# A change to a kernel

A Trainium2 kernel in raw Bass. Each change is traced through the code before it is run; then its result is given, and at the end why.

## The inputs

The reference program's inputs, by name, type and shape:

~~~text
x: float32 [128, 64, 256]
cond_2048: float32 [128, 512]
L0_cond_W_in: float32 [1024, 256]
L0_cond_W_conv: float32 [512, 1, 4]
L0_cond_b_conv: float32 [512]
L0_cond_ln_g: float32 [512]
L0_cond_ln_b: float32 [512]
L0_cond_W_xproj: float32 [48, 512]
L0_cond_W_dt: float32 [16, 16]
L0_cond_b_dt: float32 [16]
L0_cond_A_log: float32 [16]
L0_cond_D: float32 [512]
L0_cond_W_out: float32 [256, 512]
L1_cond_q_weight: float32 [256, 256]
L1_cond_k_weight: float32 [256, 256]
L1_cond_v_weight: float32 [256, 256]
L1_cond_w_weight: float32 [256, 256]
L1_cond_u_weight: float32 [256, 256]
~~~

## The kernel

This version passes the check below. Parts that the changes do not touch are left out, as marked.

~~~python
from contextlib import ExitStack
import concourse.bass as bass
from concourse import mybir
F32 = mybir.dt.float32
BF16 = mybir.dt.bfloat16
ALU = mybir.AluOpType
ACT = mybir.ActivationFunctionType
AX_X = mybir.AxisListType.X
ds = bass.ds
def mamba_attention_kernel(nc, x, cond, W_in, W_conv, b_conv, ln_g, ln_b, W_xproj, W_dt, b_dt, A_log, D,
                           W_out, q_w, k_w, v_w, w_w, u_w, out):
    B, S, DM = x.shape
    DI = W_conv.shape[0]
    DS = A_log.shape[0]
    TAPS = W_conv.shape[2]
    P = 128
    TOK = 2 * S
    PAIRS = 8
    TPP = B // 2 // PAIRS
    MC = DI // P
    KC = DM // P
# ... lines 22 to 27 left out
    PARTS = 3
    NPROJ = 3 * DS
# ... lines 30 to 33 left out
    with ctx:
        def sb(name, shape, dt=F32):
            return ctx.enter_context(nc.sbuf_tensor(name, shape, dt))
# ... lines 37 to 45 left out
        ident = sb("ident", [P, P])
# ... lines 47 to 52 left out
        WinT = sb("WinT", [P, KC, 2 * DI])
# ... lines 54 to 59 left out
        conv_w = sb("conv_w", [P, MC, TAPS])
# ... lines 61 to 75 left out
        st_dt = sb("st_dt", [DS, DI])
        sq_l1 = stage[:, 0:2560].rearrange("p (w k o) -> p w k o", w=5, k=KC)
        sq_cond = stage[:, 2560:3072].rearrange("p (m b) -> p m b", m=MC)
        a_x = sb("a_x", [P, DM])
# ... lines 80 to 88 stand in the diff
        a_mv = sb("a_mv", [P, 2])
        a_ve = sb("a_ve", [P, 1])
        a_nmu = sb("a_nmu", [P, 1])
        a_nb = sb("a_nb", [P, 1])
        a_rs = sb("a_rs", [P, 1])
        a_z = sb("a_z", [P, DI])
        a_xg = sb("a_xg", [P, DI])
        a_xn = sb("a_xn", [P, DI])
        a_r1 = sb("a_r1", [P, DI])
        a_parts = sb("a_parts", [P, PARTS, DI], BF16)
        a_ss = sb("a_ss", [P, 1])
        a_nrm = sb("a_nrm", [P, 2])
        a_xnT = sb("a_xnT", [P, MC, TOK])
        a_dx = sb("a_dx", [P, DI])
        a_bc = sb("a_bc", [P, P])
        a_bcT = sb("a_bcT", [NPROJ, TOK])
# ... lines 105 to 126 left out
        c_xT = sb("c_xT", [P, KC, TOK])
        c_th = sb("c_th", [P, DI])
        c_sg = sb("c_sg", [P, DI])
        c_yd = sb("c_yd", [P, DI])
        c_yg = sb("c_yg", [P, DI])
        c_ygT = sb("c_ygT", [P, MC, TOK])
        c_x1 = sb("c_x1", [P, DM])
        c_kept = sb("c_kept", [P, DM])
        c_xm = sb("c_xm", [P, DM])
# ... lines 136 to 141 left out
        c_z = sb("c_z", [P, DM])
        c_zT = sb("c_zT", [P, KC, TOK])
# ... lines 144 to 158 left out
        ps_x = [[pb(f"ps_x_{r}_{h}") for h in range(2)] for r in range(2)]
        ps_y = pb("ps_y")
# ... lines 161 to 168 stand in the diff
            c_mv c_nmu c_ve c_rs c_nb c_z c_zTp c_zT c_qv c_q c_vs c_k c_kbd c_vd c_vTp c_vbd c_sc
            c_mx c_sub c_e c_pTp c_pT c_pv c_rc c_o c_oTp c_oT c_fin c_f c_f2 c_out c_st c_keep b_seen a_st_dx""".split()
        s = {n: sem(n) for n in names}
# ... lines 172 to 182 stand in the diff
        def give_head_start(eng, name):
            for item in head_start[name].split():
                which, count = item.split(":")
                eng.sem_inc(s[which], int(count))
        TILES = PAIRS * TPP
        A_LEAD = TPP + 1
# ... lines 189 to 192 left out
        SEGMENTS = [(0, 1, 0, TPP, True, False, False, False),
                    (1, 1, 0, 1, True, True, False, False), (1, 1, 1, 1, True, True, True, False),
                    (1, 1, 2, TPP - 2, True, True, True, True), (2, PAIRS - 4, 0, TPP, True, True, True, True),
                    (last - 1, 1, 0, TPP - 1, True, True, True, True),
                    (last - 1, 1, TPP - 1, 1, False, True, True, True), (last, 1, 0, TPP, False, True, True, True)]
# ... lines 198 to 211 stand in the diff
                        before_scan(i)
                    early = ahead and j0 + nj == TPP and i < last
                    for j in range(j0, j0 + nj):
                        if early and j == TPP - 1:
# ... lines 216 to 233 left out
                           L1T[:, w, :, :].rearrange("p k o -> p (k o)")))
        groups.append(([(m * P, cond_nat[:, m * P:(m + 1) * P]) for m in range(MC)],
# ... lines 236 to 242 stand in the diff
        x_tok = x.rearrange("b t c -> (b t) c")
        o_tok = out.rearrange("b t c -> (b t) c")
        @block.sync
        def _(sp):
            sp.dma_start(st_in, W_in.rearrange("(c p) i -> p c i", p=P)).then_inc(s["w_ld"], 16)
            sp.dma_start(st_out, W_out.rearrange("(c p) i -> p c i", p=P)).then_inc(s["w_ld"], 16)
            for w, src in enumerate((q_w, k_w, v_w, w_w, u_w)):
                sp.dma_start(st_l1[:, w], src.rearrange("(c p) i -> p c i", p=P)).then_inc(s["w_ld"], 16)
            sp.dma_start(cond_nat[:, :], cond).then_inc(s["w_ld"], 16)
            sp.dma_start(st_x, W_xproj).then_inc(s["w_cst"], 16)
            sp.dma_start(st_dt[:, :], W_xproj[2 * DS:3 * DS, :]).then_inc(s["w_cst"], 16)
            sp.dma_start(wdtT[:, :], W_dt.rearrange("a b -> b a"), allow_slow_non_contiguous=True).then_inc(s["w_cst"], 16)
            sp.dma_start(d_row[:, :], D.partition_broadcast(P)).then_inc(s["w_cst"], 16)
            sp.dma_start(conv_w[:, :, :], W_conv.rearrange("(m p) o k -> p m (o k)", p=P),
                         allow_slow_non_contiguous=True).then_inc(s["w_cst"], 16)
            sp.dma_start(g_row[:, :], ln_g.partition_broadcast(P)).then_inc(s["w_cst"], 16)
            sp.dma_start(b_row[:, :], ln_b.partition_broadcast(P)).then_inc(s["w_cst"], 16)
            for j in range(TPP):
                sp.dma_start(a_col[j * DS:(j + 1) * DS, 0:1], A_log.unsqueeze(1),
# ... lines 262 to 268 stand in the diff
            sp.dma_start(row_dram[:, 0:DM], cond_nat[:, 0:DM]).then_inc(s["w_row"], 16)
            def load_xs(sl, at, h):
                sp.wait_ge(s["b_spread"], 2 * STEPS * sl - (1 - h) * STEPS)
                for r in range(2):
                    quad = 32 * (2 * h + r)
                    sp.dma_start(xs_sb[quad:quad + PARTS * TPP, :, :],
                                 xs_dram[ds(at, 1), r, :, h * HALF:(h + 1) * HALF, :]
                                 .rearrange("o q t c -> (o q) t c")).then_inc(s[f"b_ld_xs{h}"], 16)
            def load_ahead(a):
                sp.wait_ge(s["a_xTp"], a + 2)
                sp.dma_start(a_x[:, :], x_tok[ds((a + 1) % TILES * TOK, TOK), :]).then_inc(s["a_ld"], 16)
            def store_bct(a):
                sp.wait_ge(s["a_bcT"], 2 * a + 4)
                for r in range(2):
                    sp.dma_start(bct_dram[ds(a // TPP, 1), r, ds(a % TPP, 1)].rearrange("o u k t -> (o u k) t"),
                                 a_bcT[:, r * S:(r + 1) * S]).then_inc(s["a_st"], 16)
            def store_xn(a):
                sp.wait_ge(s["a_p3"], a + 2)
                sp.wait_ge(s["a_p2"], a + 2)
                for r in range(2):
                    for q in range(PARTS):
                        sp.dma_start(xs_dram[ds(a // TPP * SLICES, SLICES), r, ds(a % TPP + q * TPP, 1), :, :]
                                     .rearrange("l o t c -> l (o t) c"),
                                     a_parts[r * S:(r + 1) * S, q, :]).then_inc(s["a_st"], 16)
# ... lines 293 to 306 stand in the diff
                    c = sl - C1_LAG
                    sp.wait_ge(s["c_yd"], c + 1)
# ... lines 309 to 324 left out
                if C2:
                    c = sl - C2_LAG
                    sp.wait_ge(s["c_f"], c + 1)
                    for r in range(2):
                        sp.dma_start(c_wu[r * S:(r + 1) * S, :, :].rearrange("p w o -> p (w o)"),
                                     row_dram[ds(c * 2 + r, 1), DM:3 * DM].to_broadcast([S, 2 * DM]))\
                            .then_inc(s["c_ld_wu"], 16)
                if C3:
                    c = sl - C3_LAG
                    sp.wait_ge(s["c_out"], c + 2)
# ... lines 335 to 342 stand in the diff
                load_xs(sl + 2, (sl + 1) % TILES, 0)
                load_xs(sl + 2, (sl + 1) % TILES, 1)
                if A:
                    store_bct(sl + A_LEAD)
                sp.wait_ge(s["b_yev"], sl + 2)
# ... lines 348 to 380 left out
            sp.wait_ge(s["b_ld_xs0"], 32 * (TILES + 2))
            sp.wait_ge(s["b_ld_xs1"], 32 * (TILES + 2))
        @block.gpsimd
        def _(pool):
            give_head_start(pool, "pool")
            pool.memset(ident[:, :], 0.0).then_inc(s["w_pool"], 1)
            pool.memset(mask[:, :], 1.0).then_inc(s["w_pool"], 1)
            pool.memset(band, 1.0).then_inc(s["w_pool"], 1)
            pool.memset(half_pow[:, 0:1], -0.5).then_inc(s["w_pool"], 1)
            pool.memset(half_pow[:, 1:2], 0.5).then_inc(s["w_pool"], 1)
# ... lines 391 to 397 stand in the diff
                               pattern=[[-1, P]], channel_multiplier=1).then_inc(s["w_pool"], 1)
            pool.affine_select(out=mask[:, :], in_=mask[:, :], compare_op=ALU.is_ge, fill=0.0, base=0,
                               pattern=[[-HD, HPC]], channel_multiplier=1).then_inc(s["w_pool"], 1)
            pool.affine_select(out=band, in_=band, compare_op=ALU.is_ge, fill=0.0, base=0,
                               pattern=[[DS * TPP, P // TPP], [1, P]], channel_multiplier=-DS).then_inc(s["w_pool"], 1)
            pool.wait_ge(s["w_pool"], 8)
            pool.affine_select(out=mask[:, :], in_=mask[:, :], compare_op=ALU.is_ge, fill=0.0, base=HD - 1,
# ... lines 405 to 410 stand in the diff
                pool.tensor_tensor(a_ve[:, :], a_mv[:, 1:2], eps[:, 0:1], ALU.add).then_inc(s["a_ve"], 1)
                pool.tensor_tensor(a_nmu[:, :], a_mv[:, 0:1], neg_one[:, :], ALU.mult).then_inc(s["a_nmu"], 1)
                pool.wait_ge(s["a_ve"], n + 1)
                pool.wait_ge(s["a_z"], n)
                pool.tensor_tensor(a_rs[:, :], a_ve[:, :], half_pow[:, 0:1], ALU.pow).then_inc(s["a_rs"], 1)
                pool.wait_ge(s["a_nmu"], n + 1)
                pool.wait_ge(s["a_rs"], n + 1)
                pool.tensor_tensor(a_nb[:, :], a_rs[:, :], a_nmu[:, :], ALU.mult).then_inc(s["a_nb"], 1)
            def a_affine(n):
                pool.wait_ge(s["a_z"], n + 1)
                pool.tensor_tensor(a_xg[:, :], a_z[:, :], g_row[:, :], ALU.mult).then_inc(s["a_xg"], 1)
                pool.wait_ge(s["a_xg"], n + 1)
                pool.wait_ge(s["a_xnTp"], n)
                pool.wait_ge(s["a_dx"], n)
                pool.wait_ge(s["a_ss"], n)
                pool.wait_ge(s["a_p1"], n)
                pool.tensor_tensor(a_xn[:, :], a_xg[:, :], b_row[:, :], ALU.add).then_inc(s["a_xn"], 1)
            def a_first_rest(n):
                pool.wait_ge(s["a_p1"], n + 1)
                pool.wait_ge(s["a_p2"], n)
                pool.tensor_tensor(a_r1[:, :], a_xn[:, :], a_parts[:, 0, :], ALU.subtract).then_inc(s["a_r1"], 1)
            def a_norm_root(n):
                pool.wait_ge(s["a_ss"], n + 1)
                pool.wait_ge(s["a_nm"], n)
                pool.tensor_tensor(a_nrm[:, 0:1], a_ss[:, :], half_pow[:, 1:2], ALU.pow).then_inc(s["a_nr"], 1)
            def a_second_rest(n):
                pool.wait_ge(s["a_p2"], n + 1)
                pool.wait_ge(s["a_st"], 128 * n)
                pool.wait_ge(s["a_r1"], n + 1)
                pool.tensor_tensor(a_parts[:, 2, :], a_r1[:, :], a_parts[:, 1, :], ALU.subtract).then_inc(s["a_p3"], 1)
            def a_skip(n):
                pool.wait_ge(s["a_xn"], n + 1)
                pool.wait_ge(s["a_st_dx"], 16 * n)
                pool.tensor_tensor(a_dx[:, :], a_xn[:, :], d_row[:, :], ALU.mult).then_inc(s["a_dx"], 1)
# ... lines 445 to 448 left out
                pool.tensor_tensor(c_yd[:, :], c_dx[:, :], c_y[:, :], ALU.add).then_inc(s["c_yd"], 1)
# ... lines 450 to 453 left out
                pool.tensor_tensor(c_xm[:, :], c_x1[:, :], c_s1[:, :], ALU.mult).then_inc(s["c_xm"], 1)
            def c_norm(n):
# ... lines 456 to 460 left out
                pool.wait_ge(s["c_z"], n)
# ... lines 462 to 464 left out
                pool.tensor_tensor(c_nb[:, :], c_rs[:, :], c_nmu[:, :], ALU.mult).then_inc(s["c_nb"], 1)
            def c_final(n):
                pool.wait_ge(s["c_f"], n + 1)
                pool.tensor_tensor(c_f2[:, :], c_f[:, 0, :], c_f[:, 1, :], ALU.add).then_inc(s["c_f2"], 1)
                pool.wait_ge(s["c_f2"], n + 1)
# ... lines 470 to 484 stand in the diff
                if C3:
                    c_final(n3)
# ... lines 487 to 491 left out
                if A:
                    a_norm(na)
                    a_affine(na)
                    a_first_rest(na)
# ... lines 496 to 501 stand in the diff
                if C2:
                    c_style(n2)
# ... lines 504 to 508 left out
            def zero_state(i):
                pool.wait_ge(s["b_read"], 2 * S * i + 2 * STEPS)
# ... lines 511 to 515 left out
        def _(pe):
# ... lines 517 to 520 left out
            for g, (moves, _) in enumerate(groups):
# ... lines 522 to 525 left out
                mm.then_inc(s["w_tp"], 1)
            pe.wait_ge(s["w_cst"], W_CONSTS * 16)
            pe.wait_ge(s["w_ev"], NG)
            for m in range(MC):
                pe.transpose(ps_c1[:, m * NPROJ:(m + 1) * NPROJ], st_x[:, m * P:(m + 1) * P],
                             ident[0:NPROJ, 0:NPROJ])
            for m in range(MC):
                mm = pe.matmul(ps_c2[:, m * DS:(m + 1) * DS], st_dt[:, m * P:(m + 1) * P], wdtT[:, :],
# ... lines 534 to 541 stand in the diff
                    if w < 3:
                        for c in range(KC):
                            for k in range(KC):
                                mm = pe.matmul(dst[:, c * B:(c + 1) * B], sq_l1[:, w, k, c * P:(c + 1) * P],
                                               sq_cond[:, k, :], start=(k == 0), stop=(k == KC - 1))
                    else:
                        for k in range(KC):
                            mm = pe.matmul(dst[:, 0:DM], sq_cond[:, KC + k, :], sq_l1[:, w, k, :],
                                           start=(k == 0), stop=(k == KC - 1))
# ... lines 551 to 583 stand in the diff
            def a_transpose_xn(n, bank=ps_a):
                pe.wait_ge(s["a_z"], n + 1)
                pe.wait_ge(s["a_bcT"], 2 * n)
                pe.wait_ge(s["a_xn"], n + 1)
                for m in range(MC):
                    mm = pe.transpose(bank[:, m * TOK:(m + 1) * TOK], a_xn[:, m * P:(m + 1) * P], ident[:, :])
                mm.then_inc(s["a_xnTp"], 1)
            def a_project_bc(n, bank=ps_a):
                pe.wait_ge(s["a_xnT"], n + 1)
                for m in range(MC):
                    mm = pe.matmul(bank[:, 0:NPROJ], a_xnT[:, m, :], WxT[:, m, :], start=(m == 0), stop=(m == MC - 1))
                mm.then_inc(s["a_proj"], 1)
            def a_transpose_bc(n, bank=ps_a):
                pe.wait_ge(s["a_bc"], 2 * n + 2)
                pe.transpose(bank[:, 0:TOK], a_bc[:, :], ident[:, :]).then_inc(s["a_bcTp"], 1)
# ... lines 599 to 671 left out
            def c_scores(n, c):
                bank = (ps_c1, ps_c2)[c]
# ... lines 674 to 679 left out
            def c_transpose_p(n, c):
                bank = (ps_c1, ps_c2)[c]
# ... lines 682 to 694 left out
            def c_transpose_o(n):
                pe.wait_ge(s["c_o"], n + 1)
                for c in range(KC):
                    mm = pe.transpose(ps_c2[:, c * TOK:(c + 1) * TOK],
                                      c_o[:, c * HPC:(c + 1) * HPC, :].rearrange("p h d -> p (h d)"), ident[:, :])
                mm.then_inc(s["c_oTp"], 1)
            def c_project_wu(n):
                pe.wait_ge(s["c_oT"], n + 1)
                for a, (lhs, w) in enumerate(((c_oT, 3), (c_vsT, 4))):
                    for k in range(KC):
# ... lines 705 to 729 stand in the diff
                    c_transpose_o(n3)
                if C2:
                    c_transpose_yg(n2)
                spread(sl + 1, 1, 0)
# ... lines 734 to 741 stand in the diff
                    c_project_out(n2)
# ... lines 743 to 749 stand in the diff
                    c_transpose_z(n2)
# ... lines 751 to 759 stand in the diff
                spread(sl + 1, 6, 0)
# ... lines 761 to 814 left out
        def _(act):
# ... lines 816 to 829 left out
            act.activation(stage[:, 0:2560], L1T[:, :, :, :].rearrange("p w k o -> p (w k o)"), ACT.Square)\
                .then_inc(s["w_sq"], 1)
            act.activation(stage[:, 2560:3072], condT[:, :, :].rearrange("p m b -> p (m b)"), ACT.Square)\
                .then_inc(s["w_sq"], 1)
            def take_sums():
                for w, src in enumerate((ps_y, ps_x[0][0], ps_x[0][1], ps_x[1][0], ps_x[1][1])):
                    act.wait_ge(s["w_dp"], w + 1)
                    act.activation(dm_x[:, w * DM:(w + 1) * DM], src[:, 0:DM], ACT.Copy, bias=1e-8)\
                        .then_inc(s["w_de"], 1)
# ... lines 839 to 854 stand in the diff
                act.wait_ge(s["a_xg"], n)
                act.activation(a_z[:, :], ps_a[:, :], ACT.Identity, bias=a_nb[:, :], scale=a_rs[:, :])\
                    .then_inc(s["a_z"], 1)
            def a_first_part(n):
                act.wait_ge(s["a_xn"], n + 1)
                act.wait_ge(s["a_st"], 128 * n)
                act.wait_ge(s["a_r1"], n)
                act.activation(a_parts[:, 0, :], a_xn[:, :], ACT.Copy).then_inc(s["a_p1"], 1)
            def a_square_sum(n):
                act.wait_ge(s["a_xn"], n + 1)
                act.wait_ge(s["a_nr"], n)
                act.activation(a_th[:, :], a_xn[:, :], ACT.Square, accum_out=a_ss[:, :]).then_inc(s["a_ss"], 1)
            def a_second_part(n):
                act.wait_ge(s["a_r1"], n + 1)
                act.activation(a_parts[:, 1, :], a_r1[:, :], ACT.Copy).then_inc(s["a_p2"], 1)
            def a_take_xnT(n, bank=ps_a):
                act.wait_ge(s["a_xnTp"], n + 1)
                act.wait_ge(s["a_proj"], n)
                act.activation(a_xnT[:, :, :].rearrange("p m t -> p (m t)"), bank[:, :], ACT.Copy)\
                    .then_inc(s["a_xnT"], 1)
            def a_take_bcT(n, bank=ps_a):
                act.wait_ge(s["a_bcTp"], n + 1)
                act.wait_ge(s["a_st"], 128 * n)
                act.activation(a_bcT[0:2 * DS, :], bank[0:2 * DS, 0:TOK], ACT.Copy).then_inc(s["a_bcT"], 1)
                act.activation(a_bcT[2 * DS:NPROJ, :], bank[2 * DS:NPROJ, 0:TOK], ACT.Tanh,
                               bias=bdt_col[2 * DS:NPROJ, :]).then_inc(s["a_bcT"], 1)
# ... lines 881 to 918 left out
            def c_block_keys(n):
                act.wait_ge(s["c_k"], n + 1)
                act.wait_ge(s["c_sc"], 2 * n)
                for h in range(HPC):
                    ins = act.activation(c_kbd[:, h, :, :].rearrange("p k t -> p (k t)"), ps_c1[:, 0:KC * TOK],
                                         ACT.Copy, scale=mask[:, h:h + 1])
                ins.then_inc(s["c_kbd"], 1)
            def c_block_values(n):
                act.wait_ge(s["c_vTp"], n + 1)
                act.wait_ge(s["c_pv"], n)
                for r in range(2):
                    for a in range(2):
                        ins = act.activation(
# ... lines 932 to 940 left out
            def c_take_pT(n, c):
                act.wait_ge(s["c_pTp"], 2 * n + c + 1)
                act.wait_ge(s["c_pv"], n)
                act.activation(c_pT[:, c, :, :].rearrange("p a t -> p (a t)"), (ps_c1, ps_c2)[c][:, :], ACT.Copy)\
                    .then_inc(s["c_pT"], 1)
            def c_take_oT(n):
                act.wait_ge(s["c_oTp"], n + 1)
# ... lines 948 to 967 stand in the diff
                if C3:
# ... lines 969 to 980 stand in the diff
                    c_double_v(n2)
                if A:
# ... lines 983 to 988 stand in the diff
                if A:
# ... lines 990 to 995 stand in the diff
                    a_first_part(na)
                if C2:
                    c_take_pT(n2, 1)
                if A:
                    a_square_sum(na)
# ... lines 1001 to 1030 left out
            run(act, fill, slice_, drain, after_first=take_sums)
        @block.vector
        def _(dve):
            dve.memset(a_xr[:, :, :, :], 0.0).then_inc(s["w_scale"], 1)
# ... lines 1035 to 1043 stand in the diff
            dve.tensor_reduce(gc[1][:, 0, 0:P], band.rearrange("p g m -> p m g"), AX_X, ALU.add).then_inc(s["w_pool"], 1)
# ... lines 1045 to 1070 stand in the diff
            def demodulate():
                dve.wait_ge(s["w_dm"], 1)
                dve.tensor_tensor(dm_t, rsq, rsq, ALU.mult).then_inc(s["w_dm"], 1)
                dve.wait_ge(s["w_dm"], 2)
                dve.tensor_tensor(dm_t, dm_t, dm_x, ALU.mult).then_inc(s["w_dm"], 1)
                dve.wait_ge(s["w_dm"], 3)
                dve.tensor_scalar(dm_t, dm_t, -0.5, 1.5, ALU.mult, ALU.add).then_inc(s["w_dm"], 1)
                dve.wait_ge(s["w_dm"], 4)
                dve.tensor_tensor(rsq, rsq, dm_t, ALU.mult).then_inc(s["w_dpow"], 1)
                dve.wait_ge(s["w_dpow"], 1)
                dve.scalar_tensor_tensor(qk_scale[:, :, :].rearrange("p c b -> p (c b)"), dco[:, 0, :], HD ** -0.5,
                                         dco[:, 1, :], ALU.mult, ALU.mult).then_inc(s["w_scale"], 1)
# ... lines 1083 to 1101 stand in the diff
            def a_mean_var(n):
                dve.wait_ge(s["a_ve"], n)
                dve.wait_ge(s["a_nmu"], n)
                dve.wait_ge(s["a_st1"], n + 1)
                dve.sem_inc(s["a_seen"], 1)
                dve.bn_aggr(a_mv[:, :], a_bn[:, :]).then_inc(s["a_mv"], 1)
            def a_bound_norm(n):
                dve.wait_ge(s["a_nr"], n + 1)
                dve.tensor_scalar(a_nrm[:, 1:2], a_nrm[:, 0:1], 1.0, None, ALU.min).then_inc(s["a_nm"], 1)
            def a_scale_b(n, bank=ps_a):
                dve.wait_ge(s["a_proj"], n + 1)
                dve.wait_ge(s["a_nm"], n + 1)
                dve.wait_ge(s["a_bcTp"], n)
                dve.tensor_copy(a_bc[:, DS:NPROJ], bank[:, DS:NPROJ]).then_inc(s["a_bc"], 1)
                dve.tensor_scalar(a_bc[:, 0:DS], bank[:, 0:DS], a_nrm[:, 1:2], None, ALU.mult).then_inc(s["a_bc"], 1)
# ... lines 1117 to 1195 left out
            def c_divide(n):
# ... lines 1197 to 1201 left out
                dve.tensor_tensor(c_o[:, :, :], pv[:, :, 0:HD], bcast_mid(c_rc[:, :], HD), ALU.mult)\
                    .then_inc(s["c_o"], 1)
            def c_demodulate(n):
                dve.wait_ge(s["c_fin"], n + 1)
                dve.wait_ge(s["c_f2"], n)
# ... lines 1207 to 1221 stand in the diff
                a = sl + A_LEAD
                c2 = sl - C2_LAG
                dve.wait_ge(s["b_prep"], 8 * (i + 2))
                dve.wait_ge(s["b_cm"], 2 * (i + 2))
# ... lines 1226 to 1231 left out
                if C3:
                    c_demodulate(n3)
# ... lines 1234 to 1240 stand in the diff
                    c_residual(n2)
                scan_add(sl + 1, j * STEPS + 2, 2, 1)
# ... lines 1243 to 1246 left out
                scan_clip(sl + 1, j * STEPS + 2, 2, 1)
                scan_add(sl + 1, j * STEPS + 3, 3, 0)
# ... lines 1249 to 1256 stand in the diff
                    a_stats(na)
                    a_mean_var(na)
# ... lines 1259 to 1334 left out
~~~

## The check

Each version is built for the chip and then run in the instruction-level simulator with its race detector on. The run must end, and the outputs must be finite and agree with the reference within bounds. A version can fail by a data race, a semaphore race, a deadlock, NaN or inf, wrong values, a read of memory that it has not written, or a refusal by the build. The simulator fills memory that was never written with NaN and refuses most reads of bytes that still belong to an earlier tile. The race detector takes semaphore waits and drains, with what follows from them, as order. Queue order serves between TensorE's matmuls and transposes, except in the row-tile case below; on another engine it does not order a compute instruction's write after an earlier compute instruction's read, whatever the distance. It also counts as data races, when nothing orders them, two engines on one PSUM bank and 32-partition quadrant, reads included; two matmuls from different row tiles of one tiling mode into one bank and quadrant; and two Pool instructions in which different Q7 cores both read or both write the same 16 partitions, the cores being counted from each operand's start partition. A wait on an engine's compute instruction covers its earlier compute instructions. Most reads of SBUF or PSUM bytes last written under another tensor's name are refused, padding included.

## Change 1, to the kernel above

~~~diff
--- before.py
+++ after.py
@@ -80,9 +80,9 @@
         a_xT = sb("a_xT", [P, KC, TOK])
         PADT = S + TAPS - 1
         a_xr = sb("a_xr", [P, MC, 2, PADT])
-        conv_diag = sb("conv_diag", [P, MC, TAPS, P])
-        bias_in = sb("bias_in", [P, DI], BF16)
-        ones = sb("ones", [P, P], BF16)
+        conv_b = sb("conv_b", [P, MC])
+        a_tap = sb("a_tap", [P, TAPS, MC, TOK])
+        a_cv = sb("a_cv", [P, MC * TOK])
         a_th = sb("a_th", [P, MC * TOK])
         a_xc = sb("a_xc", [P, MC, TOK])
         a_bn = sb("a_bn", [P, 6])
@@ -161,8 +161,8 @@
         ps_a = pb("ps_a")
         ps_c1 = pb("ps_c1")
         ps_c2 = pb("ps_c2")
-        names = """w_ld w_cst w_tp w_ev w_sq w_dp w_de w_dpow w_scale w_row w_a w_pool w_bc w_diag w_bias w_dm
-            a_ld a_st a_xTp a_xT a_inp a_xr a_conv a_th a_xc a_xcT a_st1 a_seen a_mv a_nmu a_ve a_rs a_nb
+        names = """w_ld w_cst w_tp w_ev w_sq w_dp w_de w_dpow w_scale w_row w_a w_pool w_bc w_dm
+            a_ld a_st a_xTp a_xT a_inp a_xr a_tap a_half a_conv a_th a_xc a_xcT a_st1 a_seen a_mv a_nmu a_ve a_rs a_nb
             a_z a_xg a_xn a_p1 a_r1 a_p2 a_p3 a_ss a_nr a_nm a_xnTp a_xnT a_dx a_proj a_bc a_bcTp a_bcT
             b_ld_raw b_prep b_cm b_ld_xs0 b_ld_xs1 b_spread b_u b_g b_read b_yev b_cms b_yst
             c_ld_x c_ld_dx c_ld_s1 c_ld_wu c_xTp c_xT c_gate c_th c_sg c_yd c_yg c_ygTp c_ygT c_ld_y c_wout c_x1 c_xm c_st1 c_seen
@@ -172,11 +172,11 @@
         head_start = {
             "dve": """a_xr:1 a_xc:1 a_st1:1 a_mv:1 a_nm:1 a_bc:2 b_prep:8 b_cms:2 b_u:20 b_g:16 c_sg:1 c_yg:1
                 c_x1:1 c_st1:1 c_mv:1 c_q:1 c_vs:1 c_mx:2 c_sub:2 c_rc:1 c_o:1 c_f:1""",
-            "pe": """a_xTp:1 a_inp:1 a_conv:1 a_xcT:1 a_xnTp:1 a_proj:1 a_bcTp:1 b_spread:16 b_read:16 c_xTp:1
+            "pe": """a_xTp:1 a_inp:1 a_xcT:1 a_xnTp:1 a_proj:1 a_bcTp:1 b_spread:16 b_read:16 c_xTp:1
                 c_gate:1 c_ygTp:1 c_wout:1 c_zTp:1 c_qv:1 c_k:1 c_vTp:1 c_sc:2 c_pTp:2 c_pv:1 c_oTp:1 c_fin:1""",
-            "act": """a_xT:1 a_th:1 a_z:1 a_p1:1 a_ss:1 a_p2:1 a_xnT:1 a_bcT:2 b_yev:1 c_xT:1 c_th:1 c_ygT:1 c_z:1 c_zT:1
+            "act": """a_xT:1 a_tap:4 a_th:1 a_z:1 a_p1:1 a_ss:1 a_p2:1 a_xnT:1 a_bcT:2 b_yev:1 c_xT:1 c_th:1 c_ygT:1 c_z:1 c_zT:1
                 c_kbd:1 c_keep:1 c_vd:1 c_vbd:1 c_e:2 c_pT:2 c_oT:1""",
-            "pool": """b_cm:2 a_nmu:1 a_ve:1 a_rs:1 a_nb:1 a_xg:1 a_xn:1 a_r1:1 a_p3:1 a_nr:1 a_dx:1 c_yd:1 c_xm:1
+            "pool": """b_cm:2 a_half:2 a_conv:1 a_nmu:1 a_ve:1 a_rs:1 a_nb:1 a_xg:1 a_xn:1 a_r1:1 a_p3:1 a_nr:1 a_dx:1 c_yd:1 c_xm:1
                 c_nmu:1 c_ve:1 c_rs:1 c_nb:1 c_f2:1 c_out:1""",
             "sp": "a_ld:16 a_st:128 a_st_dx:16 b_ld_raw:96 b_ld_xs0:32 b_ld_xs1:32 b_yst:64 c_ld_x:16 c_ld_dx:16 c_ld_y:16 c_ld_s1:32 c_ld_wu:32 c_st:16",
         }
@@ -198,14 +198,16 @@
         def nothing():
             pass
         def run(eng, fill, slice_, drain, before_scan=None, ahead=False, after_first=nothing, before_last=nothing):
-            fill(0, True, False)
+            fill(0, True, False, False)
             after_first()
-            for t in range(1, A_LEAD):
-                fill(t, True, True)
+            fill(1, True, True, False)
+            for t in range(2, A_LEAD):
+                fill(t, True, True, True)
             before_last()
+            fill(A_LEAD, True, True, True)
             if ahead:
                 before_scan(0)
-            fill(A_LEAD, False, True)
+            fill(A_LEAD + 1, False, False, True)
             for i0, ni, j0, nj, *stages in SEGMENTS:
                 for i in range(i0, i0 + ni):
                     if j0 == 0 and before_scan and not ahead:
@@ -236,7 +238,7 @@
                        condT[:, :, :].rearrange("p m b -> p (m b)")))
         NG = len(groups)
         W_LOADS = 5 + 3
-        W_CONSTS = 8 + TPP
+        W_CONSTS = 9 + TPP
         W_POOL = 12
         def bcast_mid(ap, n):
             return ap.unsqueeze(2).to_broadcast([ap.shape[0], ap.shape[1], n])
@@ -262,7 +264,8 @@
                              allow_slow_non_contiguous=True).then_inc(s["w_cst"], 16)
             sp.dma_start(bdt_col[2 * DS:3 * DS, :], b_dt.unsqueeze(1),
                          allow_slow_non_contiguous=True).then_inc(s["w_cst"], 16)
-            sp.dma_start(a_xg[:, :], b_conv.partition_broadcast(P)).then_inc(s["w_bc"], 16)
+            sp.dma_start(conv_b[:, :], b_conv.rearrange("(m p) -> p m", p=P),
+                         allow_slow_non_contiguous=True).then_inc(s["w_cst"], 16)
             give_head_start(sp, "sp")
             sp.dma_start(a_x[:, :], x_tok[0:TOK, :]).then_inc(s["a_ld"], 16)
             sp.wait_ge(s["w_ld"], 16 * W_LOADS)
@@ -293,14 +296,14 @@
             def store_dx(a):
                 sp.wait_ge(s["a_dx"], a + 2)
                 sp.dma_start(dx_dram[ds(a, 1)].rearrange("u p c -> (u p) c"), a_dx[:, :]).then_inc(s["a_st_dx"], 16)
-            def fill(t, front, back):
-                if front:
+            def fill(t, first, second, third):
+                if first:
                     load_ahead(t)
-                if back:
-                    store_xn(t - 1)
-                    store_bct(t - 1)
-                if front:
-                    store_dx(t)
+                if third:
+                    store_xn(t - 2)
+                    store_bct(t - 2)
+                if second:
+                    store_dx(t - 1)
             def serve_c(i, j, C1, C2, C3):
                 sl = i * SLICES + j
                 if C1:
@@ -335,8 +338,8 @@
                     sp.dma_start(o_tok[ds(c * TOK, TOK), :], c_out[:, :]).then_inc(s["c_st"], 16)
             def slice_(i, j, A, C1, C2, C3):
                 sl = i * SLICES + j
-                if A:
-                    load_ahead(sl + A_LEAD)
+                if sl + A_LEAD + 1 < TILES:
+                    load_ahead(sl + A_LEAD + 1)
                 serve_c(i, j, C1, C2, C3)
                 if not (isinstance(i, int) and i == last):
                     sp.wait_ge(s["a_st"], 128 * (sl + A_LEAD + 1))
@@ -391,7 +394,6 @@
             pool.memset(eps[:, 0:1], 4e-5)
             pool.memset(eps[:, 1:2], 1e-5)
             pool.memset(neg_one[:, :], -1.0)
-            pool.memset(bias_in[:, :], 0.0).then_inc(s["w_bc"], 1)
             pool.memset(a_bc[:, :], 0.0).then_inc(s["w_bc"], 1)
             pool.wait_ge(s["w_pool"], 5)
             pool.affine_select(out=ident[:, :], in_=ident[:, :], compare_op=ALU.not_equal, fill=1.0, base=0,
@@ -405,6 +407,15 @@
                                pattern=[[HD, HPC]], channel_multiplier=-1).then_inc(s["w_pool"], 1)
             pool.affine_select(out=band, in_=band, compare_op=ALU.is_ge, fill=0.0, base=DS - 1,
                                pattern=[[-DS * TPP, P // TPP], [-1, P]], channel_multiplier=DS).then_inc(s["w_pool"], 1)
+            def a_convolve(n):
+                def taps(k):
+                    return a_tap[:, k, :, :].rearrange("p m t -> p (m t)")
+                for k in range(2):
+                    pool.wait_ge(s["a_tap"], 4 * n + 2 * k + 2)
+                    pool.tensor_tensor(taps(2 * k), taps(2 * k), taps(2 * k + 1), ALU.add).then_inc(s["a_half"], 1)
+                pool.wait_ge(s["a_half"], 2 * n + 2)
+                pool.wait_ge(s["a_xc"], n)
+                pool.tensor_tensor(a_cv[:, :], taps(0), taps(2), ALU.add).then_inc(s["a_conv"], 1)
             def a_norm(n):
                 pool.wait_ge(s["a_mv"], n + 1)
                 pool.wait_ge(s["a_nb"], n)
@@ -470,15 +481,18 @@
                 pool.wait_ge(s["c_keep"], n + 1)
                 pool.wait_ge(s["c_st"], 16 * n)
                 pool.tensor_tensor(c_out[:, :], c_f2[:, :], c_kept[:, :], ALU.add).then_inc(s["c_out"], 1)
-            def fill(t, front, back):
-                if back:
-                    a_norm_root(t)
-                    a_first_rest(t)
-                    a_second_rest(t)
-                if front:
-                    a_norm(t + 1)
-                    a_affine(t + 1)
-                    a_skip(t + 1)
+            def fill(t, first, second, third):
+                if third:
+                    a_norm_root(t - 1)
+                    a_first_rest(t - 1)
+                    a_second_rest(t - 1)
+                if second:
+                    a_norm(t)
+                if first:
+                    a_convolve(t + 1)
+                if second:
+                    a_affine(t)
+                    a_skip(t)
             def slice_(i, j, A, C1, C2, C3):
                 sl = i * SLICES + j
                 na, n1, n2, n3 = sl + A_LEAD + 1, sl - C1_LAG + 1, sl - C2_LAG + 1, sl - C3_LAG + 1
@@ -496,6 +510,8 @@
                     a_norm_root(na)
                     a_skip(na)
                     a_second_rest(na)
+                if na < TILES:
+                    a_convolve(na + 1)
             def drain(i, j, C1, C2, C3):
                 sl = i * SLICES + j
                 n1, n2, n3 = sl - C1_LAG + 1, sl - C2_LAG + 1, sl - C3_LAG + 1
@@ -534,8 +550,7 @@
                                start=True, stop=True)
             mm.then_inc(s["w_tp"], 1)
             pe.wait_ge(s["w_ev"], NG + 2)
-            pe.wait_ge(s["w_diag"], 1)
-            pe.wait_ge(s["w_bias"], 6)
+            pe.wait_ge(s["w_bc"], 1)
             def sum_squares():
                 pe.wait_ge(s["w_sq"], 2)
                 for w, dst in enumerate((ps_y, ps_x[0][0], ps_x[0][1], ps_x[1][0], ps_x[1][1])):
@@ -551,33 +566,30 @@
                     mm.then_inc(s["w_dp"], 1)
             def sums_taken():
                 pe.wait_ge(s["w_de"], 5)
-            def a_transpose_x(n, two_banks=False):
+            def a_transpose_x(n, bank=ps_a):
                 pe.wait_ge(s["a_ld"], 16 * (n + 1))
-                if two_banks:
-                    pe.wait_ge(s["a_z"], n)
+                if bank is ps_a:
+                    pe.wait_ge(s["a_bcT"], 2 * (n - 1))
                 else:
-                    pe.wait_ge(s["a_bcT"], 2 * n)
+                    pe.wait_ge(s["a_xr"], n)
                 for k in range(KC):
-                    mm = pe.transpose(ps_a[:, k * TOK:(k + 1) * TOK], a_x[:, k * P:(k + 1) * P], ident[:, :])
+                    mm = pe.transpose(bank[:, k * TOK:(k + 1) * TOK], a_x[:, k * P:(k + 1) * P], ident[:, :])
                 mm.then_inc(s["a_xTp"], 1)
-            def a_project_in(n):
+            def a_project_in(n, bank=ps_a):
                 pe.wait_ge(s["a_xT"], n + 1)
                 for m in range(MC):
                     for k in range(KC):
-                        mm = pe.matmul(ps_a[:, m * TOK:(m + 1) * TOK], WinT[:, k, m * P:(m + 1) * P], a_xT[:, k, :],
+                        mm = pe.matmul(bank[:, m * TOK:(m + 1) * TOK], WinT[:, k, m * P:(m + 1) * P], a_xT[:, k, :],
                                        start=(k == 0), stop=(k == KC - 1))
                 mm.then_inc(s["a_inp"], 1)
-            def a_convolve(n):
-                pe.wait_ge(s["a_xr"], n + 1)
-                for m in range(MC):
-                    dst = ps_a[:, m * TOK:(m + 1) * TOK]
-                    for tap in range(TAPS):
-                        pe.matmul(dst.rearrange("p (r t) -> p r t", r=2), conv_diag[:, m, tap, :],
-                                  a_xr[:, m, :, tap:tap + S], start=(tap == 0), stop=False)
-                    mm = pe.matmul(dst, bias_in[:, m * P:(m + 1) * P], ones[:, :], start=False, stop=True)
-                mm.then_inc(s["a_conv"], 1)
-            def a_transpose_xc(n):
+            def a_transpose_xc(n, shared=True):
                 pe.wait_ge(s["a_xc"], n + 1)
+                if not shared:
+                    pe.wait_ge(s["a_z"], n)
+                elif n < TILES:
+                    pe.wait_ge(s["a_xr"], n + 2)
+                else:
+                    pe.wait_ge(s["a_bcT"], 2 * n)
                 for m in range(MC):
                     mm = pe.transpose(ps_a[:, m * P:(m + 1) * P], a_xc[:, m, :], ident[:, :])
                 mm.then_inc(s["a_xcT"], 1)
@@ -705,25 +717,22 @@
                         mm = pe.matmul(ps_c2[:, a * DM:(a + 1) * DM], lhs[:, k, :], L1T[:, w, k, :],
                                        start=(k == 0), stop=(k == KC - 1))
                 mm.then_inc(s["c_fin"], 1)
-            def fill(t, front, back):
-                if front:
-                    a_transpose_x(t + 1, two_banks=True)
-                    a_project_in(t + 1)
-                if back:
-                    a_transpose_xn(t, ps_c1)
-                if front:
-                    a_convolve(t + 1)
-                if back:
-                    a_project_bc(t, ps_c1)
-                if front:
-                    a_transpose_xc(t + 1)
-                if back:
-                    a_transpose_bc(t, ps_c1)
+            def fill(t, first, second, third):
+                if first:
+                    a_transpose_x(t + 1, ps_c2)
+                    a_project_in(t + 1, ps_c2)
+                if third:
+                    a_transpose_xn(t - 1, ps_c1)
+                if second:
+                    a_transpose_xc(t, shared=False)
+                if third:
+                    a_project_bc(t - 1, ps_c1)
+                    a_transpose_bc(t - 1, ps_c1)
             def slice_(i, j, A, C1, C2, C3):
                 sl = i * SLICES + j
                 na, n1, n2, n3 = sl + A_LEAD + 1, sl - C1_LAG + 1, sl - C2_LAG + 1, sl - C3_LAG + 1
-                if A:
-                    a_transpose_x(na)
+                if na < TILES:
+                    a_transpose_x(na + 1)
                 spread(sl + 1, 0, 0)
                 spread(sl + 1, 0, 1)
                 if C3:
@@ -734,8 +743,8 @@
                 spread(sl + 1, 1, 1)
                 if C3:
                     c_project_wu(n3)
-                if A:
-                    a_project_in(na)
+                if na < TILES:
+                    a_project_in(na + 1)
                 spread(sl + 1, 2, 0)
                 spread(sl + 1, 2, 1)
                 if C2:
@@ -743,7 +752,7 @@
                 spread(sl + 1, 3, 0)
                 spread(sl + 1, 3, 1)
                 if A:
-                    a_convolve(na)
+                    a_transpose_xc(na)
                 spread(sl + 1, 4, 0)
                 spread(sl + 1, 4, 1)
                 if C2:
@@ -751,9 +760,6 @@
                 read_out(sl + 1, 0)
                 if C2:
                     c_project_k(n2)
-                if A:
-                    a_transpose_xc(na)
-                if C2:
                     c_project_qv(n2)
                 spread(sl + 1, 5, 0)
                 spread(sl + 1, 5, 1)
@@ -839,16 +845,26 @@
                 act.wait_ge(s["w_de"], 5)
                 act.activation(dco[:, :, :].rearrange("p w o -> p (w o)"), dm_x, ACT.Sqrt).then_inc(s["w_de"], 1)
                 act.activation(table_in[:, :], half_pow[:, 0:1], ACT.Tanh)
-            def a_take_xT(n):
+            def a_take_xT(n, bank=ps_a):
                 act.wait_ge(s["a_xTp"], n + 1)
                 act.wait_ge(s["a_inp"], n)
-                act.activation(a_xT[:, :, :].rearrange("p k t -> p (k t)"), ps_a[:, 0:KC * TOK], ACT.Copy)\
+                act.activation(a_xT[:, :, :].rearrange("p k t -> p (k t)"), bank[:, 0:KC * TOK], ACT.Copy)\
                     .then_inc(s["a_xT"], 1)
+            def a_taps(n, taps):
+                act.wait_ge(s["a_xr"], n + 1)
+                act.wait_ge(s["a_conv"], n)
+                for tap in taps:
+                    for m in range(MC):
+                        bias = conv_b[:, m:m + 1] if tap == 0 else 0.0
+                        ins = act.activation(a_tap[:, tap, m, :].rearrange("p (r t) -> p r t", r=2),
+                                             a_xr[:, m, :, tap:tap + S], ACT.Identity, bias=bias,
+                                             scale=conv_w[:, m, tap:tap + 1])
+                    ins.then_inc(s["a_tap"], 1)
             def a_tanh(n):
                 act.wait_ge(s["a_conv"], n + 1)
                 act.wait_ge(s["a_ss"], n)
                 act.wait_ge(s["a_xc"], n)
-                act.activation(a_th[:, :], ps_a[:, :], ACT.Tanh, scale=0.5).then_inc(s["a_th"], 1)
+                act.activation(a_th[:, :], a_cv[:, :], ACT.Tanh, scale=0.5).then_inc(s["a_th"], 1)
             def a_normalise(n):
                 act.wait_ge(s["a_nb"], n + 1)
                 act.wait_ge(s["a_st1"], n + 1)
@@ -948,20 +964,23 @@
                 act.wait_ge(s["c_fin"], n)
                 act.activation(c_oT[:, :, :].rearrange("p c t -> p (c t)"), ps_c2[:, 0:KC * TOK], ACT.Copy)\
                     .then_inc(s["c_oT"], 1)
-            def fill(t, front, back):
-                if front:
-                    a_take_xT(t + 1)
-                if back:
-                    a_first_part(t)
-                    a_square_sum(t)
-                    a_take_xnT(t, ps_c1)
-                    a_second_part(t)
-                if front:
-                    a_tanh(t + 1)
-                if back:
-                    a_take_bcT(t, ps_c1)
-                if front:
-                    a_normalise(t + 1)
+            def fill(t, first, second, third):
+                if first:
+                    a_take_xT(t + 1, ps_c2)
+                if third:
+                    a_first_part(t - 1)
+                    a_square_sum(t - 1)
+                if second:
+                    a_tanh(t)
+                if third:
+                    a_take_xnT(t - 1, ps_c1)
+                    a_second_part(t - 1)
+                if first:
+                    a_taps(t + 1, range(TAPS))
+                if second:
+                    a_normalise(t)
+                if third:
+                    a_take_bcT(t - 1, ps_c1)
             def slice_(i, j, A, C1, C2, C3):
                 sl = i * SLICES + j
                 na, n1, n2, n3 = sl + A_LEAD + 1, sl - C1_LAG + 1, sl - C2_LAG + 1, sl - C3_LAG + 1
@@ -969,12 +988,14 @@
                     c_take_oT(n3)
                 if C2:
                     c_take_ygT(n2)
-                if A:
-                    a_take_xT(na)
+                if na < TILES:
+                    a_take_xT(na + 1)
+                if A:
+                    a_tanh(na)
                 if C2:
                     c_normalise(n2)
-                if A:
-                    a_tanh(na)
+                if na < TILES:
+                    a_taps(na + 1, [0])
                 if C2:
                     c_take_zT(n2)
                     c_block_keys(n2)
@@ -983,6 +1004,9 @@
                     a_normalise(na)
                 if C2:
                     c_block_values(n2)
+                if na < TILES:
+                    a_taps(na + 1, [1])
+                if C2:
                     c_keep(n2)
                     c_exp(n2, 0)
                     c_take_pT(n2, 0)
@@ -990,6 +1014,8 @@
                     a_take_xnT(na)
                 if C2:
                     c_exp(n2, 1)
+                if na < TILES:
+                    a_taps(na + 1, [2, 3])
                 if C1:
                     c_take_xT(n1)
                 if A:
@@ -1035,9 +1061,8 @@
             dve.memset(c_vbd[:, :, :, :, :], 0.0).then_inc(s["w_scale"], 1)
             dve.memset(zeros[:, :], 0.0).then_inc(s["w_scale"], 1)
             dve.memset(cms[:, :, :, :], 0.0).then_inc(s["w_scale"], 1)
-            dve.memset(ones[:, :], 1.0).then_inc(s["w_scale"], 1)
             give_head_start(dve, "dve")
-            dve.wait_ge(s["w_scale"], 5)
+            dve.wait_ge(s["w_scale"], 4)
             for a in range(2):
                 dve.memset(c_vbd[a * S:(a + 1) * S, :, :, a, HD:VW], 1.0).then_inc(s["w_scale"], 1)
             dve.wait_ge(s["w_pool"], W_POOL - 2)
@@ -1045,26 +1070,10 @@
             dve.wait_ge(s["w_pool"], W_POOL - 1)
             dve.tensor_copy(sel[:, :], gc[1][:, 0, 0:P]).then_inc(s["w_pool"], 1)
             dve.wait_ge(s["w_cst"], W_CONSTS * 16)
-            for m in range(MC):
-                for tap in range(TAPS):
-                    ins = dve.tensor_scalar(conv_diag[:, m, tap, :], ident[:, :], conv_w[:, m, tap:tap + 1], None,
-                                            ALU.mult)
-            ins.then_inc(s["w_diag"], 1)
-            dve.wait_ge(s["w_bc"], 18)
-            dve.tensor_copy(a_parts[:, 0, :], a_xg[:, :]).then_inc(s["w_bias"], 1)
-            dve.wait_ge(s["w_bias"], 1)
-            dve.tensor_tensor(a_r1[:, :], a_xg[:, :], a_parts[:, 0, :], ALU.subtract).then_inc(s["w_bias"], 1)
-            dve.wait_ge(s["w_bias"], 2)
-            dve.tensor_copy(a_parts[:, 1, :], a_r1[:, :]).then_inc(s["w_bias"], 1)
-            dve.wait_ge(s["w_bias"], 3)
-            dve.tensor_copy(bias_in[0:1, :], a_parts[0:1, 0, :]).then_inc(s["w_bias"], 1)
-            dve.tensor_copy(bias_in[32:33, :], a_parts[32:33, 1, :]).then_inc(s["w_bias"], 1)
-            dve.tensor_tensor(bias_in[64:65, :], a_r1[64:65, :], a_parts[64:65, 1, :], ALU.subtract)\
-                .then_inc(s["w_bias"], 1)
             dve.wait_ge(s["w_a"], 1)
             dve.tensor_scalar(a_col[:, 1:2], a_col[:, 1:2], -0.01, None, ALU.mult).then_inc(s["w_scale"], 1)
             rsq = dco[:, :, :].rearrange("p w o -> p (w o)")
-            dve.wait_ge(s["w_scale"], 8)
+            dve.wait_ge(s["w_scale"], 7)
             def invert_roots():
                 dve.wait_ge(s["w_de"], 6)
                 dve.reciprocal(rsq, rsq).then_inc(s["w_dm"], 1)
@@ -1083,19 +1092,19 @@
                 dve.tensor_tensor(v_scale[:, :, :].rearrange("p c b -> p (c b)"), dco[:, 2, :],
                                   condT[:, KC:2 * KC, :].rearrange("p c b -> p (c b)"), ALU.mult)\
                     .then_inc(s["w_scale"], 1)
-                dve.wait_ge(s["w_scale"], 10)
-            def a_add_style(a, n):
+                dve.wait_ge(s["w_scale"], 9)
+            def a_add_style(a, n, bank=ps_a):
                 dve.wait_ge(s["a_inp"], n + 1)
-                dve.wait_ge(s["a_conv"], n)
+                dve.wait_ge(s["a_tap"], 4 * n)
                 dve.tensor_tensor(a_xr[:, :, :, TAPS - 1:PADT],
-                                  ps_a[:, :].rearrange("p (m r t) -> p m r t", m=MC, r=2),
+                                  bank[:, :].rearrange("p (m r t) -> p m r t", m=MC, r=2),
                                   condT[:, :, ds(a * 2, 2)].unsqueeze(3).to_broadcast([P, MC, 2, S]), ALU.add)\
                     .then_inc(s["a_xr"], 1)
             def a_silu(n):
                 dve.wait_ge(s["a_th"], n + 1)
                 dve.wait_ge(s["a_xcT"], n)
                 dve.scalar_tensor_tensor(a_xc[:, :, :].rearrange("p m t -> p (m t)"), a_th[:, :], 1.0,
-                                         ps_a[:, :], ALU.add, ALU.mult).then_inc(s["a_xc"], 1)
+                                         a_cv[:, :], ALU.add, ALU.mult).then_inc(s["a_xc"], 1)
             def a_stats(n):
                 dve.wait_ge(s["a_xcT"], n + 1)
                 dve.bn_stats(a_bn[:, :], ps_a[:, :]).then_inc(s["a_st1"], 1)
@@ -1207,15 +1216,16 @@
                 dve.wait_ge(s["c_ld_wu"], 32 * (n + 1))
                 dve.tensor_tensor(c_f[:, :, :].rearrange("p w o -> p (w o)"), ps_c2[:, :],
                                   c_wu[:, :, :].rearrange("p w o -> p (w o)"), ALU.mult).then_inc(s["c_f"], 1)
-            def fill(t, front, back):
-                if front:
-                    a_add_style(t, t + 1)
-                    a_silu(t + 1)
-                    a_stats(t + 1)
-                    a_mean_var(t + 1)
-                if back:
-                    a_bound_norm(t)
-                    a_scale_b(t, ps_c1)
+            def fill(t, first, second, third):
+                if first:
+                    a_add_style(t, t + 1, ps_c2)
+                if second:
+                    a_silu(t)
+                    a_stats(t)
+                    a_mean_var(t)
+                if third:
+                    a_bound_norm(t - 1)
+                    a_scale_b(t - 1, ps_c1)
             def slice_(i, j, A, C1, C2, C3):
                 sl = i * SLICES + j
                 na, n1, n2, n3 = sl + A_LEAD + 1, sl - C1_LAG + 1, sl - C2_LAG + 1, sl - C3_LAG + 1
@@ -1234,7 +1244,9 @@
                 scan_add(sl + 1, j * STEPS + 1, 1, 1)
                 scan_clip(sl + 1, j * STEPS + 1, 1, 0)
                 if A:
-                    a_add_style(a, na)
+                    a_silu(na)
+                if na < TILES:
+                    a_add_style(a + 1, na + 1)
                 scan_clip(sl + 1, j * STEPS + 1, 1, 1)
                 scan_add(sl + 1, j * STEPS + 2, 2, 0)
                 if C2:
@@ -1249,8 +1261,6 @@
                 scan_add(sl + 1, j * STEPS + 3, 3, 1)
                 scan_clip(sl + 1, j * STEPS + 3, 3, 0)
                 scan_clip(sl + 1, j * STEPS + 3, 3, 1)
-                if A:
-                    a_silu(na)
                 scan_add(sl + 1, j * STEPS + 4, 4, 0)
                 scan_add(sl + 1, j * STEPS + 4, 4, 1)
                 if A:
~~~

### Trace

1. Hunks in order.
 - Buffers: `conv_diag`, `bias_in`, `ones` go; `conv_b`, `a_tap`, `a_cv` come.
 - Semaphores: `w_diag`, `w_bias` go; `a_tap`, `a_half` come. Head starts: `a_tap:4` on ACT, `a_half:2 a_conv:1` on Pool.
 - `run`: `fill` takes three flags and gets one more trip.
 - `W_CONSTS` 8+TPP becomes 9+TPP. SP: `conv_b` DMA, fill shifted, load one tile further ahead.
 - Pool: `bias_in` memset gone, `a_convolve` added, fill reordered.
 - PE: setup waits changed; x transpose and projection take a `bank`; `a_convolve` removed; `a_transpose_xc` gets waits and moves earlier.
 - ACT: `a_taps` added, `a_tanh` reads `a_cv`, orders changed.
 - DVE: `w_scale` counts 5, 8, 10 become 4, 7, 9; diagonal and bias setup gone; `a_add_style` waits `a_tap`; `a_silu` reads `a_cv` and moves earlier.

2. Shapes. A bank of 512 fp32 holds MC*TOK with TOK=128, so MC=4, DI=512. The code relies on TAPS=4. `a_tap` takes 8192 bytes per partition, as `conv_diag` did. The rest is +16+2048-1024-256 = +784 bytes. The whole sum cannot be formed. The semaphore count is unchanged.

3. Setup counts. `w_cst` increments: `st_x, st_dt, wdtT, d_row, conv_w, g_row, b_row` make 7, then TPP of `a_col`, then `bdt_col`, then `conv_b`: 9+TPP. `w_scale`: `a_xr, c_vbd, zeros, cms` = 4; two `c_vbd` memsets give 6; `a_col` gives 7; `qk_scale` and `v_scale` give 9. All three waits match. Any wait on `w_scale` by another engine in left-out lines cannot be checked.

4. Which orders went with the removed waits? DVE's `w_bc` 18 protected `a_bc` (Pool memset, then DVE write). PE now has `pe.wait_ge(s["w_bc"], 1)`, and `a_scale_b` waits `a_proj` from PE, so the order follows. PE's `w_diag` also covered DVE's setup such as `sel`. PE's second x transpose waits `a_xr` 2, which DVE raises after all that setup, before any `spread`. ACT reads `conv_w` and `conv_b` with no `w_cst` wait printed, but `a_taps` waits `a_xr` n+1, raised by DVE after `dve.wait_ge(s["w_cst"], W_CONSTS * 16)`. That value is more than the head start of 1 for n=1. The zero padding in `a_xr` is ordered the same way.

5. `run` by hand, with TPP=4 as an example: A_LEAD=5. First stage runs for t=0..5, n=1..6; second for t=1..5, n=1..5; third for t=2..6, n=1..5. Slice 0 has na=6: second and third stage of 6, first stage of 7. With TILES=32, `na < TILES` holds to sl=25, whose first stage is n=32. A's last slice is sl=26, na=32. Every n occurs once in each stage. Loads: 6 in fill and 26 in slices, the same total as 5 and 27 before. `load_ahead(t)` waits `a_xTp` t+2, transpose n=t+1 done.

6. Tap counters, n=1. Head start 4; taps 0 and 1 give 6 = 4n+2; taps 2 and 3 give 8 = 4n+4. `a_half` goes 2, 3, 4 and the third add waits 2n+2 = 4. `a_conv` becomes 2 = n+1. At n=7, with counts 28 and 14, the waits are 30, 32 and 16. Each of these semaphores has its increments, after the head start, from compute instructions of one engine, so no different increment can meet a wait.

7. Can ACT overwrite `a_tap` while Pool still reads? `a_taps(n)` waits `a_conv` n, so the final add of n-1, hence Pool's earlier pair adds, are complete. Can DVE overwrite `a_xr` under ACT's reads? `dve.wait_ge(s["a_tap"], 4 * n)` means all four taps of n-1. `a_cv` is rewritten after `a_xc` n: `a_silu(n-1)` has read it, and that waited on `a_th` from the tanh reader. Pool's in-place adds cover 128 partitions from 0, so each core keeps to its own 16. All closed.

8. `a_th` is shared with `a_square_sum`. In fill the order is square sum of t-1, then tanh of t, which waits `a_ss` t. The square sum's wait for `a_xn` follows from `a_z`, statistics, `a_xcT` and `a_xc`, so silu of t-1 had read first.

9. PSUM in fill. `ps_c2` is evicted from setup under `w_ev` NG+2. For n: transpose waits `a_xr` n (DVE's read of n-1 done), projection waits `a_xT` n+1 (ACT's read done), DVE reads after `a_inp`. `ps_a`: `a_transpose_xc` waits `a_z` n, and `a_normalise` itself waits `a_st1`, so both readers finished. `ps_c1` keeps its waits `a_bcT` 2n and `a_xnT`.

10. PSUM in slices, all in `ps_a`. At na=6 transpose of 7 waits `a_bcT` 12: head 2 plus five tiles at 2. ACT's normalise of 5 precedes that on its queue, and a wait covers it. Projection of 7 waits `a_xT`; DVE reads; `a_transpose_xc(6)` waits `a_xr` 8, exactly the add for 7. `a_transpose_xn(6)` waits `a_z` 7. At na=32 no projection exists and `a_bcT` 64 stands for tile 31. Any use of `ps_a` by the left-out C code is not visible. No bank conflict is found.

11. Does fill deadlock? Trip t: ACT's tanh(t) needs convolve(t), on Pool in trip t-1. PE's Txc(t) needs silu(t), which follows add_style(t+1), needing only Pin(t+1), earlier on PE. Pool's a_norm(t) needs Txc(t); convolve(t+1) needs taps(t+1), which ACT issues before normalise(t); affine(t) follows normalise. ACT's second part of t-1 needs Pool's first rest, at the start of Pool's trip. The chain is acyclic. At t=0 convolve(1) needs only `a_xc` 1, a head start.

12. Slices: DVE's early silu(na) needs tanh(na), which follows `c_take_ygT` and `a_take_xT`; their PE producers precede spread 2. It also needs convolve(na) from the end of Pool's previous slice, whose inputs are that slice's ACT work. add_style(na+1) needs Pin(na+1), issued before spread 2, so PE's Txc wait before spread 4 can be met. Pool's convolve(na+1) at the end needs taps that ACT issues mid-slice. No cycle appears in the printed order.

13. Did a moved wait serve C work? Removing Txc between `c_project_k` and `c_project_qv` takes away cover at that point, but slices with A false ran both without it, with C2 true, in the passing version. That supports independent waits.

14. Values and legality. tap0 carries the bias, the adds give all four products, and tanh and silu receive the same sum as before, in fp32. ACT takes [P,1] scale and bias as `a_normalise` does; the Trainium skill says scale and bias may be immediates or per-partition operands. Pool operands are SBUF only. `condT` is indexed by a+1 for na+1, tile for tile.

15. Nothing fails in the printed lines. The riskiest new access is the projection of tile na+1 sharing `ps_a` with tile na, closed by `pe.wait_ge(s["a_xr"], n + 2)`. The remaining doubt lies in left-out waits and space. The forecast is a pass.

Verdict before the run: it passes the check (chance of passing: 80 in 100).

### Result

The version passed the check. It also gave the right result on a Trainium2 chip.

## Why change 1 passed

A near version deadlocked:

~~~text
DeadlockException: Deadlock detected!
simulate(): machine quiescent with 24 timeline(s) still parked — deadlock:
  Core 0: SP waits for an instruction of its own.
  Core 0: SP is stuck at I-209 (DMACopy, kernel.py:372): a_st (Sem115) is 1024 and must be >= 1152. SP I-225 (DMACopy, kernel.py:293) would add 16, but comes 12 instructions after this wait, on the same engine; 455 more instructions would add to it.
  Core 0: ACT is stuck at I-18816 (EventSemaphore, just before kernel.py:878): a_st (Sem115) is 1024 and must be >= 1152. SP I-225 (DMACopy, kernel.py:293) would add 16, but comes 12 instructions after I-209, where SP is stuck; 455 more instructions would add to it.
[cut]
~~~

From that version to this one:

~~~diff
--- before.py
+++ after.py
@@ -205,7 +205,7 @@
                 fill(t, True, True, True)
             before_last()
+            fill(A_LEAD, True, True, True)
             if ahead:
                 before_scan(0)
-            fill(A_LEAD, True, True, True)
             fill(A_LEAD + 1, False, False, True)
             for i0, ni, j0, nj, *stages in SEGMENTS:
~~~

The near version broke at the start of the scan. On SP, `fill` under `third` runs `store_xn(t - 2)` and `store_bct(t - 2)`, one trip later than the old `t - 1`. Each tile sends 2·3 + 2 = 8 DMAs of 16, so `a_st` rises by 128 per tile from its head start of 128. The message's 1152 is therefore the head start plus eight tiles. SP's 1024 is seven.

Trips t = 2 to A_LEAD-1 store tiles 0 to A_LEAD-3. With seven stored, A_LEAD is 9 and TPP is 8. The missing tile 7 is stored by `fill(A_LEAD, True, True, True)`, which here stands before `before_scan(0)`. In the near version it stood after, so SP waited at I-209, a DMACopy, while I-225, which would add to `a_st`, came 12 instructions later on the same engine. I-209 lies in left-out code; the two versions differ only in which side of this fill `before_scan(0)` stands, so it belongs to that call. ACT's stop, likely a `128 * n` wait with n = 9, follows from it.

The old kernel stored tile `t - 1` in trips up to A_LEAD-1, which also gave eight tiles, so its order was safe. The rule comes from the message and code: a wait needs its increments issued earlier on that engine or by another engine. The near version was not run on a chip.

The trace in hindsight. The forecast was right. No step's conclusion is false, but step 11 says "only" twice where a wait on `a_tap` is also needed: `a_add_style` for t+1 also waits for the taps of t, which ACT issues in trip t-1, and convolve(1) also waits for its own taps. Neither wait makes a cycle. Step 5 ran the fill trips, giving each stage every n once, and steps 6 to 12 closed the tap, bank and slice waits. Step 5's TPP of 4 was an example; the message gives 8, and its counting holds there. No step set `before_scan(0)` against the SP stores: steps 11 and 12 found no cycle among the printed waits but left out `a_st`, where the near version stopped. The pass answers the doubts on left-out C uses of `ps_a` (step 10), left-out `w_scale` waits (step 3) and space (step 2). Step 13 rested on an inference from slices with A false, which the pass supports.

To carry over. When a pipeline fill gains a stage and its stores move a trip later, recount how many tiles are stored before the first consumer's wait on the same queue, and place the extra trip before that consumer.
